# A change to a kernel

A Trainium2 kernel in raw Bass. Each change is traced through the code before it is run; then its result is given, and at the end why.

## The inputs

From the reference program:

~~~python
kernel_name = 'mk_adj_ffn_d1_adj_r2_6334aa'
_drawn_inputs = setup_inputs
def setup_inputs(seed: int=0):
    np.random.seed(seed)
    _w = jnp.asarray
    def _rec_inputs():
        import jax
        import jax.numpy as jnp
        _gk = jax.random.key(seed)
        x = -0.0002422 + 1 * jax.random.normal(jax.random.fold_in(_gk, 1), (32, 256, 512), jnp.float32)
        _w = (1.0 + jnp.arange(256, dtype=jnp.float32)) ** (-0.5)
        _w = _w / _w.mean()
        _pij = jnp.clip(0.03125 * _w[:, None] * _w[None, :], 0.0, 1.0)
        _a = jax.random.uniform(jax.random.fold_in(_gk, 2), (32, 256, 256)) < _pij
        adj = _a.astype(jnp.int32)
        return (x, adj)
    x, adj = _rec_inputs()
    def _L0_gnn_setup():
        import jax, jax.numpy as jnp
        import numpy as np
        IN_DIM = 512
        OUT_DIM = 512
        BATCH = 128
        NUM_OBJS = 100
        key = jax.random.key(seed)
        k1, k2, k3, k4, k5 = jax.random.split(key, 5)
        stdv = 1.0 / np.sqrt(OUT_DIM)
        feature = jax.random.normal(k1, (BATCH, NUM_OBJS, IN_DIM), dtype=jnp.float32)
        graph = jax.random.randint(k2, (BATCH, NUM_OBJS, NUM_OBJS), 0, 2, dtype=jnp.int32)
        weight = jax.random.uniform(k3, (IN_DIM, OUT_DIM), dtype=jnp.float32, minval=-stdv, maxval=stdv)
        wq = jax.random.uniform(k4, (IN_DIM, OUT_DIM), dtype=jnp.float32, minval=-stdv, maxval=stdv)
        wk = jax.random.uniform(k5, (IN_DIM, OUT_DIM), dtype=jnp.float32, minval=-stdv, maxval=stdv)
        return {'feature': feature, 'graph': graph, 'weight': weight, 'wq': wq, 'wk': wk}
    _L0_gnn_all = _L0_gnn_setup()
    _L0_gnn_in = {k: v for k, v in _L0_gnn_all.items() if k in ('weight', 'wq', 'wk')}
    del _L0_gnn_all
    def _L0_ffn_setup():
        import jax, jax.numpy as jnp
        import numpy as np
        CAPACITY_FACTOR = 0.5
        NUM_HEADS = 16
        key = jax.random.key(seed)
        ks = jax.random.split(key, 6)
        B, N, D = (4, 2048, 512)
        s = 1.0 / np.sqrt(D)
        return {'token_inputs': jax.random.normal(ks[0], (B, N, D), jnp.float32), 'Wg': jax.random.normal(ks[1], (D, 1), jnp.float32) * s, 'Wq': jax.random.normal(ks[2], (D, D), jnp.float32) * s, 'Wk': jax.random.normal(ks[3], (D, D), jnp.float32) * s, 'Wv': jax.random.normal(ks[4], (D, D), jnp.float32) * s, 'Wo': jax.random.normal(ks[5], (D, D), jnp.float32) * s}
    _L0_ffn_all = _L0_ffn_setup()
    _L0_ffn_in = {k: v for k, v in _L0_ffn_all.items() if k in ('Wg', 'Wq', 'Wk', 'Wv', 'Wo')}
    del _L0_ffn_all
    return {'x': x, 'adj': adj, 'L0_gnn_weight': _L0_gnn_in['weight'], 'L0_gnn_wq': _L0_gnn_in['wq'], 'L0_gnn_wk': _L0_gnn_in['wk'], 'L0_ffn_Wg': _L0_ffn_in['Wg'], 'L0_ffn_Wq': _L0_ffn_in['Wq'], 'L0_ffn_Wk': _L0_ffn_in['Wk'], 'L0_ffn_Wv': _L0_ffn_in['Wv'], 'L0_ffn_Wo': _L0_ffn_in['Wo']}
def setup_inputs(seed=0):
    import zlib
    import numpy as np
    out = dict(_drawn_inputs(seed))
    spreads = {}
    factors = {}
    for name, (base, spread) in spreads.items():
        noise = np.random.default_rng([zlib.crc32(name.encode()), seed]).standard_normal(out[name].shape)
        drawn = base * np.exp(spread * noise) if base else spread * noise
        out[name] = jnp.asarray(drawn.astype(out[name].dtype))
    for name, factor in factors.items():
        out[name] = (out[name] * factor).astype(out[name].dtype)
    return out
~~~

## The kernel

This version passes the check below. Parts that the changes do not touch are left out, as marked.

~~~python
import math
from contextlib import ExitStack
import concourse.bass as bass
from concourse import mybir
def gnn_then_routed_attention(nc, x, adj_t, gnn_w, gnn_wq_t, gnn_wk_t, gate_w, wq, wk, wv, wo, out):
    fp32, fp16, i32 = mybir.dt.float32, mybir.dt.float16, mybir.dt.int32
    ALU, ACT, AX = mybir.AluOpType, mybir.ActivationFunctionType, mybir.AxisListType
    BATCHES, TOKENS, DIM = x.shape
    P = 128
    TC = TOKENS // P
    KC = DIM // P
    PICKED = TOKENS // 2
    HEADS = 16
    DH = DIM // HEADS
    GROUPS = P // DH
    EPS = 1e-5
    TINY = 2.0 ** -126
    FOLD = 2.0 ** -15
    assert PICKED == P and TC == 2 and KC == 4 and GROUPS == KC
    ctx = ExitStack()
    with ctx:
        def sb(name, shape, dt=fp32):
            return ctx.enter_context(nc.sbuf_tensor(name, shape, dt))
        def sem(name):
            return ctx.enter_context(nc.semaphore(name))
        def pair(name, shape):
            return [sb(f"{name}_hi", shape, fp16), sb(f"{name}_lo", shape, fp16)]
        NW = 7
        w_raw = sb("w_raw", [P, NW - 3, KC * DIM])
        w_split = [pair(f"w{i}", [P, KC, DIM]) for i in range(NW)]
        gnn_qk = pair("gnn_qk", [P, KC, DIM])
# ... lines 32 to 37 left out
        w_scale = sb("w_scale", [P, NW])
# ... lines 39 to 45 left out
        ident16 = sb("ident16", [P, P], fp16)
# ... lines 47 to 51 left out
        x_in = [sb(f"x_in{i}", [P, TC, DIM]) for i in range(2)]
# ... lines 53 to 56 left out
        var_eps = [sb(f"var_eps{i}", [P, TC]) for i in range(2)]
        rstd = [sb(f"rstd{i}", [P, TC]) for i in range(2)]
        xn = sb("xn", [P, TC, DIM])
        xn_t = pair("xn_t", [P, KC, TOKENS])
        xqk_t = pair("xqk_t", [P, KC, TOKENS])
        al_masked = sb("al_masked", [P, TC, TOKENS])
        al_relu = sb("al_relu", [P, TC, TOKENS])
# ... lines 64 to 71 left out
        xn2_s = pair("xn2_s", [P, TC, DIM])
# ... lines 73 to 80 left out
        pick = sb("pick", [P, TC, PICKED], fp16)
# ... lines 82 to 94 left out
        banks = [ctx.enter_context(nc.psum_tensor(f"bank{i}", [P, DIM], fp32)) for i in range(8)]
        S, B = banks[:4], banks[4:]
        ps_xqk = [S[0], S[1]]
        ps_ot = S[2]
        ps_z = S[2]
        ps_pick_t = S[2][:, 0:TOKENS // 2].bitcast(fp16)
        ps_proj = S[3]
        ps_alpha = S[3]
# ... lines 103 to 105 left out
        ps_sel = [B[2], B[3]]
        ps_q, ps_k, ps_v = B[2], B[3], B[0]
        ps_y = [B[1], B[2]]
        ps_xt = [B[3], B[0]]
        ps_msg = [B[1], B[2]]
        ps_o = [B[3], B[0]]
        ps_bound = [B[1], B[1], S[2], S[2]]
        consts_zeroed = sem("consts_zeroed")
        consts_ready = sem("consts_ready")
        w_max_ready = sem("w_max_ready")
# ... lines 116 to 122 left out
        w_scale_ready = sem("w_scale_ready")
        w_hi_ready = sem("w_hi_ready")
        w_lo_ready = sem("w_lo_ready")
        w1_hi_ready = sem("w1_hi_ready")
        qk_psum = sem("qk_psum")
        qk_hi_ready = sem("qk_hi_ready")
        qk_lo_ready = sem("qk_lo_ready")
        unscale_ready = sem("unscale_ready")
        stats1_ready = sem("stats1_ready")
        moments1_ready = sem("moments1_ready")
        var1_ready = sem("var1_ready")
        rstd1_ready = sem("rstd1_ready")
        xn_ready = sem("xn_ready")
# ... lines 136 to 140 left out
        xn2_hi_ready = sem("xn2_hi_ready")
        xn2_lo_ready = sem("xn2_lo_ready")
        xt_psum = sem("xt_psum")
        xt_hi_ready = sem("xt_hi_ready")
        xt_lo_ready = sem("xt_lo_ready")
# ... lines 146 to 156 left out
        y_psum = sem("y_psum")
# ... lines 158 to 168 left out
        pick_ready = sem("pick_ready")
        sel_psum = sem("sel_psum")
        sel_hi_ready = sem("sel_hi_ready")
        sel_lo_ready = sem("sel_lo_ready")
        pick_psum = sem("pick_psum")
# ... lines 174 to 182 left out
        v_lo_ready = sem("v_lo_ready")
# ... lines 184 to 199 left out
        out_psum = sem("out_psum")
        out_ready = sem("out_ready")
        gate_row_loaded = sem("gate_row_loaded")
        w_loaded = [sem(f"w{i}_loaded") for i in range(NW)]
        x_loaded = [sem(f"x_loaded{i}") for i in range(2)]
        adj_loaded = [sem(f"adj_loaded{i}") for i in range(2)]
        out_stored = [sem(f"out_stored{i}") for i in range(2)]
        WGROUPS = [(0, 2), (2, 3), (3, 5), (5, NW)]
# ... lines 208 to 210 left out
        def periods(engine, period):
            period(0, 0, 0, gnn=True, attn=False, tail=False, nxt=True)
            period(1, 0, 1, gnn=True, attn=True, tail=False, nxt=True)
            with engine.Fori(1, BATCHES // 2 - 1) as half:
                period(half * 2, half, 0, gnn=True, attn=True, tail=True, nxt=True)
                period(half * 2 + 1, half, 1, gnn=True, attn=True, tail=True, nxt=True)
            end = BATCHES // 2
            period(BATCHES - 2, end - 1, 0, gnn=True, attn=True, tail=True, nxt=True)
            period(BATCHES - 1, end - 1, 1, gnn=True, attn=True, tail=True, nxt=False)
            period(BATCHES, end, 0, gnn=False, attn=True, tail=True, nxt=False)
            period(BATCHES + 1, end, 1, gnn=False, attn=False, tail=True, nxt=False)
        def first(t):
            return isinstance(t, int) and t == 0
        def slot(half, par, back):
            return (par - back) % 2, half + (par - back) // 2
        block = ctx.enter_context(nc.Block())
        @block.sync
        def _(sp):
            def load_x(b, buf):
                sp.dma_start(x_in[buf][:, :, :], x_view[b]).then_inc(x_loaded[buf], 16)
            def load_adj(b, buf):
                sp.dma_start(adj_in[buf][:, :, :], adj_view[b]).then_inc(adj_loaded[buf], 16)
            def load_w(i, w):
                sp.dma_start(w_raw[:, i % 4, :].rearrange("p (k n) -> p k n", k=KC),
                             w.rearrange("(k p) n -> p k n", p=P)).then_inc(w_loaded[i], 16)
            load_x(0, 0)
            load_w(0, gnn_wq_t)
            load_w(1, gnn_wk_t)
            load_adj(0, 0)
            load_w(2, gnn_w)
            load_x(1, 1)
            load_adj(1, 1)
            sp.dma_start(gate_row[:, :], gate_w.partition_broadcast(P)).then_inc(gate_row_loaded, 16)
            for i, w in ((3, wq), (4, wk), (5, wv), (6, wo)):
                if i >= 4:
                    sp.wait_ge(w_lo_ready, i - 3)
                load_w(i, w)
            def period(t, half, par, gnn, attn, tail, nxt):
                if nxt and attn:
                    sp.wait_ge(x_mid_ready, (t - 1) * TC + TC)
                    load_x(t + 1, slot(half, par, -1)[0])
                if tail:
                    sp.wait_ge(out_ready, (t - 2) * TC + TC)
                    buf = slot(half, par, 2)[0]
                    sp.dma_start(out_view[t - 2], x_mid[buf][:, :, :]).then_inc(out_stored[buf], 16)
                if gnn and not (isinstance(t, int) and t + 2 >= BATCHES):
                    sp.wait_ge(al_masked_ready, t + 1)
                    load_adj(t + 2, slot(half, par, -2)[0])
            periods(sp, period)
            for buf in range(2):
                sp.wait_ge(out_stored[buf], 16 * (BATCHES // 2))
        @block.gpsimd
        def _(pool):
# ... lines 264 to 280 left out
            def inverse_std(n, b, moments_ready, var_ready, rstd_ready):
                pool.wait_ge(moments_ready, b * TC + TC)
                pool.tensor_tensor(var_eps[n][:, :], moments[n][:, :, 1], eps[:, :], ALU.add)\
                    .then_inc(var_ready, 1)
                pool.wait_ge(var_ready, b + 1)
                pool.tensor_tensor(rstd[n][:, :], var_eps[n][:, :], half_neg[:, :], ALU.pow)\
                    .then_inc(rstd_ready, 1)
            inverse_std(0, 0, moments1_ready, var1_ready, rstd1_ready)
            def period(t, half, par, gnn, attn, tail, nxt):
                if attn:
                    inverse_std(1, t - 1, moments2_ready, var2_ready, rstd2_ready)
                    for c in range(TC):
                        pool.wait_ge(xn2_hi_ready, (t - 1) * TC + c + 1)
                        pool.tensor_tensor(xn2_s[1][:, c, :], xn2[:, c, :], xn2_s[0][:, c, :], ALU.subtract)\
                            .then_inc(xn2_lo_ready, 1)
                if nxt:
                    inverse_std(0, t + 1, moments1_ready, var1_ready, rstd1_ready)
            periods(pool, period)
        @block.scalar
        def _(act):
            def high(dst, src, psum_sem, count, done, scale=1.0):
                act.wait_ge(psum_sem, count)
                act.activation(dst, src, ACT.Copy, scale=scale).then_inc(done, 1)
            def weights_high(g):
                lo, up = WGROUPS[g]
                act.wait_ge(w_scale_ready, g + 1)
                for i in range(lo, up):
                    if i != 1:
                        act.activation(w_split[i][0][:, :, :].rearrange("p k n -> p (k n)"), w_raw[:, i % 4, :],
                                       ACT.Copy, scale=w_scale[:, i:i + 1]).then_inc(w_hi_ready, 1)
            def gnn_qk_high(k):
                high(gnn_qk[0][:, k, :], S[k][:, :], qk_psum, k + 1, qk_hi_ready, scale=FOLD)
            weights_high(0)
            for i in range(2):
                high(xn_t[0][:, 2 * i:2 * i + 2, :].rearrange("p k n -> p (k n)"), ps_xt[i][:, :],
                     xt_psum, i + 1, xt_hi_ready)
            gnn_qk_high(0)
            gnn_qk_high(1)
            weights_high(1)
            gnn_qk_high(2)
            gnn_qk_high(3)
            def period(t, half, par, gnn, attn, tail, nxt):
# ... lines 323 to 328 left out
                if attn:
                    for c in range(TC):
                        act.wait_ge(xn2_ready, a * TC + c + 1)
                        act.activation(xn2_s[0][:, c, :], xn2[:, c, :], ACT.Copy).then_inc(xn2_hi_ready, 1)
                    act.wait_ge(z_ready, a * TC + TC)
                    act.activation(z_exp[:, :], z[:, :], ACT.Exp, scale=-1.0).then_inc(z_exp_ready, 1)
                if tail:
                    high(proj[0][:, :], ps_proj[:, :], proj_psum, f + 1, proj_hi_ready, scale=FOLD)
                if gnn:
                    high(xqk_t[0][:, 2:4, :].rearrange("p k n -> p (k n)"), ps_xqk[1][:, :],
                         xqk_psum, g * 2 + 2, xqk_hi_ready)
                if attn:
                    high(pick_t[:, :], ps_pick_t, pick_psum, a + 1, pick_t_ready)
                    high(sel_t[0][:, :, :].rearrange("p k n -> p (k n)"), ps_sel[0][:, :],
                         sel_psum, a * 2 + 1, sel_hi_ready)
                    high(q_t[0][:, :, :].rearrange("p k n -> p (k n)"), ps_q[:, :], q_psum, a + 1, q_hi_ready)
                    high(k_t[0][:, :, :].rearrange("p k n -> p (k n)"), ps_k[:, :], k_psum, a + 1, k_hi_ready)
                if gnn:
                    act.wait_ge(al_bias_ready, g + 1)
                    for c in range(TC):
                        act.activation(al_exp[:, c, :], al_relu[:, c, :], ACT.Exp, bias=al_bias[:, c:c + 1],
                                       scale=unscale_alpha, accum_out=al_sum[:, c:c + 1]).then_inc(al_exp_ready, 1)
                def exponentials(i):
                    act.wait_ge(s_bias_ready, a * GROUPS + i + 1)
                    for j in range(KC):
                        h = 4 * i + j
                        last = act.activation(e[:, i, j, :], ps_scores[i][:, j * P:j * P + P], ACT.Exp,
                                              bias=s_bias[:, h:h + 1], scale=unscale_scores)
                    last.then_inc(e_ready, 1)
                def y_high(c):
                    high(y[0][:, c, :], ps_y[c][:, :], y_psum, g * TC + c + 1, y_hi_ready)
                if first(t):
                    weights_high(2)
                if attn:
                    exponentials(0)
                    exponentials(1)
# ... lines 365 to 370 left out
                    exponentials(3)
                if gnn:
                    y_high(1)
                if nxt:
                    for i in range(2):
                        high(xn_t[0][:, 2 * i:2 * i + 2, :].rearrange("p k n -> p (k n)"), ps_xt[i][:, :],
                             xt_psum, (g + 1) * 2 + i + 1, xt_hi_ready)
                if first(t):
                    weights_high(3)
                if attn:
                    for i in range(GROUPS):
                        high(e_t[0][:, i, :, :].rearrange("p k n -> p (k n)"), ps_et[i][:, :],
# ... lines 383 to 385 left out
        def _(dve):
            def low(dst, src, hi, hi_sem, count, done, scale=None):
                dve.wait_ge(hi_sem, count)
                if scale is None:
                    ins = dve.tensor_tensor(dst, src, hi, ALU.subtract)
                else:
                    ins = dve.scalar_tensor_tensor(out=dst, in0=src, scalar=scale, in1=hi,
                                                   op0=ALU.mult, op1=ALU.subtract)
                ins.then_inc(done, 1)
            def weight_maximum(i):
                dve.wait_ge(w_loaded[i], 16)
                last = dve.tensor_reduce(w_max[:, i:i + 1], w_raw[:, i % 4, :], AX.X, ALU.max,
                                         apply_absolute_value=True)
                if any(i == up - 1 for _, up in WGROUPS):
                    last.then_inc(w_max_ready, 1)
            def weight_scales(g):
                lo, up = WGROUPS[g]
                n = up - lo
                dve.wait_ge(w_top_psum, g + 1)
                dve.tensor_reduce(w_top[0:n, g:g + 1], ps_bound[g][0:n, 0:P], AX.X, ALU.max)\
                    .then_inc(w_top_ready, 1)
                dve.wait_ge(w_top_ready, g + 1)
                dve.tensor_scalar(w_diag[0:n, g, 0:n], ident[0:n, 0:n], w_top[0:n, g:g + 1], None, ALU.mult)\
                    .then_inc(w_diag_ready, 1)
                dve.wait_ge(w_bound_psum, g + 1)
                dve.tensor_scalar(w_bound[:, lo:up], ps_bound[g][:, P:P + n], 1e-30, None, ALU.max)\
                    .then_inc(w_bound_ready, 1)
                dve.wait_ge(w_bound_ready, g + 1)
                dve.tensor_scalar(w_pow[:, lo:up].bitcast(i32), w_bound[:, lo:up].bitcast(i32), 0x7F800000, None,
                                  ALU.bitwise_and).then_inc(w_pow_ready, 1)
                dve.wait_ge(w_pow_ready, g + 1)
                dve.reciprocal(w_rec[:, lo:up], w_pow[:, lo:up]).then_inc(w_rec_ready, 1)
                dve.wait_ge(w_rec_ready, g + 1)
                dve.tensor_scalar(w_scale[:, lo:up], w_rec[:, lo:up], 32.0, None, ALU.mult)\
                    .then_inc(w_scale_ready, 1)
            def weight_low(i, hi_sem, count):
                low(w_split[i][1][:, :, :].rearrange("p k n -> p (k n)"), w_raw[:, i % 4, :],
                    w_split[i][0][:, :, :].rearrange("p k n -> p (k n)"), hi_sem, count, w_lo_ready,
                    scale=w_scale[:, i:i + 1])
            def gnn_qk_low(k):
                low(gnn_qk[1][:, k, :], S[k][:, :], gnn_qk[0][:, k, :], qk_hi_ready, k + 1, qk_lo_ready, scale=FOLD)
            def statistics_of(n, c, src, stats_ready):
                dve.bn_stats(stats[n][:, c, :], src[:, c, :]).then_inc(stats_ready, 1)
            def moments_of(n, moments_ready):
                dve.drain()
                for c in range(TC):
                    dve.bn_aggr(moments[n][:, c, :], stats[n][:, c, :]).then_inc(moments_ready, 1)
            def normalise(n, dst, src, b, rstd_ready, done):
                dve.wait_ge(rstd_ready, b + 1)
                for c in range(TC):
                    dve.tensor_scalar(dst[:, c, :], src[:, c, :], moments[n][:, c, 0:1], rstd[n][:, c:c + 1],
                                      ALU.subtract, ALU.mult).then_inc(done, 1)
            def xt_low(b):
                for i in range(2):
                    low(xn_t[1][:, 2 * i:2 * i + 2, :].rearrange("p k n -> p (k n)"), ps_xt[i][:, :],
                        xn_t[0][:, 2 * i:2 * i + 2, :].rearrange("p k n -> p (k n)"),
                        xt_hi_ready, b * 2 + i + 1, xt_lo_ready)
            dve.wait_ge(x_loaded[0], 16)
            for c in range(TC):
                statistics_of(0, c, x_in[0], stats1_ready)
            moments_of(0, moments1_ready)
            normalise(0, xn, x_in[0], 0, rstd1_ready, xn_ready)
            dve.wait_ge(consts_ready, 5)
            weight_maximum(0)
            weight_maximum(1)
            weight_scales(0)
            dve.wait_ge(w_scale_ready, 1)
            dve.tensor_scalar(w_split[1][0][:, :, :].rearrange("p k n -> p (k n)"), w_raw[:, 1, :],
                              w_scale[:, 1:2], None, ALU.mult).then_inc(w1_hi_ready, 1)
            weight_low(0, w_hi_ready, 1)
            weight_low(1, w1_hi_ready, 1)
            dve.scalar_tensor_tensor(out=unscale[:, 1:2], in0=w_pow[:, 0:1], scalar=1.0 / (1024.0 * FOLD),
                                     in1=w_pow[:, 1:2], op0=ALU.mult, op1=ALU.mult).then_inc(unscale_ready, 1)
            xt_low(0)
            weight_maximum(2)
            gnn_qk_low(0)
            gnn_qk_low(1)
            weight_scales(1)
            dve.wait_ge(w_scale_ready, 2)
            dve.tensor_scalar(unscale[:, 2:3], w_pow[:, 2:3], 1.0 / 32.0, None, ALU.mult).then_inc(unscale_ready, 1)
            weight_low(2, w_hi_ready, 2)
# ... lines 467 to 469 left out
            def period(t, half, par, gnn, attn, tail, nxt):
# ... lines 471 to 570 left out
                    dve.wait_ge(al_relu_ready, g * TC + TC)
                    dve.tensor_scalar(al_bias[:, :], al_max[:, :], unscale_alpha, -1.0, ALU.mult, ALU.mult)\
                        .then_inc(al_bias_ready, 1)
                if first(t):
                    weight_scales(2)
                if attn:
                    dve.wait_ge(scores_psum, a + 1)
                    for i in range(GROUPS):
# ... lines 579 to 597 left out
                if gnn:
                    for c in range(TC):
                        low(y[1][:, c, :], ps_y[c][:, :], y[0][:, c, :], y_hi_ready, g * TC + c + 1, y_lo_ready)
                if nxt:
                    xt_low(g + 1)
                if first(t):
                    weight_maximum(5)
                    weight_maximum(6)
                    weight_scales(3)
                    dve.scalar_tensor_tensor(out=unscale[:, 4:5], in0=w_pow[:, 3:4],
                                             scalar=1.0 / (1024.0 * math.sqrt(DH)), in1=w_pow[:, 4:5],
                                             op0=ALU.mult, op1=ALU.mult).then_inc(unscale_ready, 1)
                    dve.wait_ge(w_scale_ready, 4)
                    dve.scalar_tensor_tensor(out=unscale[:, 6:7], in0=w_pow[:, 5:6], scalar=1.0 / (1024.0 * FOLD),
                                             in1=w_pow[:, 6:7], op0=ALU.mult, op1=ALU.mult).then_inc(unscale_ready, 1)
                    for i in range(3, NW):
                        weight_low(i, w_hi_ready, i)
                    dve.wait_ge(unscale_ready, 4)
                if attn:
                    for i in range(GROUPS):
# ... lines 618 to 624 left out
        def _(pe):
            PASSES = ((0, 0), (0, 1), (1, 0))
            def product(dst, steps, lhs, rhs, passes=range(3)):
                for n in passes:
                    l, r = PASSES[n]
                    for k in range(steps):
                        last = pe.matmul(dst, lhs(l, k), rhs(r, k), start=(n == 0 and k == 0),
                                         stop=(n == 2 and k == steps - 1))
                return last
            def weight_bounds(g):
                lo, up = WGROUPS[g]
                n = up - lo
                pe.wait_ge(w_max_ready, g + 1)
                pe.transpose(ps_bound[g][0:n, 0:P], w_max[:, lo:up], ident[:, :]).then_inc(w_top_psum, 1)
                pe.wait_ge(w_diag_ready, g + 1)
                pe.matmul(ps_bound[g][:, P:P + n], ones[0:n, :], w_diag[0:n, g, 0:n], start=True, stop=True)\
                    .then_inc(w_bound_psum, 1)
            def transpose_x(b):
                pe.wait_ge(xn_ready, b * TC + TC)
                for i in range(2):
                    for k in (2 * i, 2 * i + 1):
                        for c in range(TC):
                            at = (k % 2) * TOKENS + c * P
                            last = pe.transpose(ps_xt[i][:, at:at + P], xn[:, c, k * P:k * P + P], ident[:, :])
                    last.then_inc(xt_psum, 1)
            pe.wait_ge(consts_ready, 5)
            transpose_x(0)
            weight_bounds(0)
            def gnn_qk_product(k, passes):
                return product(S[k][:, :], KC, lambda p, o: w_split[0][p][:, o, k * P:k * P + P],
                               lambda p, o: w_split[1][p][:, o, :], passes)
            pe.wait_ge(w_hi_ready, 1)
            pe.wait_ge(w1_hi_ready, 1)
            for k in range(KC):
                gnn_qk_product(k, range(1))
            pe.wait_ge(w_lo_ready, 2)
            for k in range(KC):
                gnn_qk_product(k, range(1, 3)).then_inc(qk_psum, 1)
                if k == 1:
                    weight_bounds(1)
            pe.wait_ge(qk_lo_ready, KC)
            def xqk(j):
                return product(ps_xqk[j // 2][:, (j % 2) * TOKENS:(j % 2 + 1) * TOKENS], KC,
                               lambda p, k: gnn_qk[p][:, k, j * P:j * P + P], lambda p, k: xn_t[p][:, k, :])
            def head_scores(tiles, groups):
                for j in tiles:
                    for n, (l, r) in enumerate(PASSES):
                        for i in groups:
                            rows = slice(i * DH, i * DH + DH)
                            last = pe.matmul(ps_scores[i][:, j * P:j * P + P], q_t[l][rows, j, :], k_t[r][rows, j, :],
                                             start=(n == 0), stop=(n == 2))
                return last
            def project(passes):
                return product(ps_proj[:, :], KC, lambda p, k: o_t[p][:, k, :],
                               lambda p, k: w_split[6][p][:, k, :], passes)
            def gnn_values(m, passes):
                return product(ps_y[m][:, :], KC, lambda p, k: xn_t[p][:, k, m * P:m * P + P],
                               lambda p, k: w_split[2][p][:, k, :], passes)
            def scores_t(m):
                return product(ps_alpha[:, m * TOKENS:(m + 1) * TOKENS], KC,
                               lambda p, k: xn_t[p][:, k, m * P:m * P + P], lambda p, k: xqk_t[p][:, k, :])
            def period(t, half, par, gnn, attn, tail, nxt):
                g, a, f = t, t - 1, t - 2
                if gnn:
                    pe.wait_ge(xt_lo_ready, g * 2 + 2)
                    xqk(0)
                if tail:
                    pe.wait_ge(o_norm_ready, f * 2 + 2)
                    for k in range(KC):
                        last = pe.transpose(ps_ot[:, k * P:k * P + P],
                                            o_norm[:, :, :].rearrange("p h d -> p (h d)")[:, k * P:k * P + P],
                                            ident[:, :])
                    last.then_inc(ot_psum, 1)
                if gnn:
                    xqk(1).then_inc(xqk_psum, 1)
                    xqk(2)
                if tail:
                    pe.wait_ge(ot_lo_ready, f + 1)
                    project(range(2))
                if attn:
                    pe.wait_ge(z_ready, a * TC + TC)
                    for c in range(TC):
                        last = pe.transpose(ps_z[:, c * P:c * P + P], z[:, c:c + 1].to_broadcast([P, P]), ident[:, :])
                    last.then_inc(z_psum, 1)
                if tail:
                    project((2,)).then_inc(proj_psum, 1)
                if gnn:
                    xqk(3).then_inc(xqk_psum, 1)
                if tail:
                    pe.wait_ge(proj_lo_ready, f + 1)
                    for c in range(TC):
                        for p in range(2):
                            last = pe.matmul(ps_out[c][:, :], pick_t[:, c * P:c * P + P], proj[p][:, :],
                                             start=(p == 0), stop=(p == 1))
                        last.then_inc(out_psum, 1)
                if attn:
                    pe.wait_ge(pick_ready, a * TC + TC)
                    for c in range(TC):
                        last = pe.transpose(ps_pick_t[:, c * P:c * P + P], pick[:, c, :], ident16[:, :])
                    last.then_inc(pick_psum, 1)
                    pe.wait_ge(xn2_lo_ready, a * TC + TC)
                    for p in range(2):
                        for k in range(KC):
                            for c in range(TC):
                                last = pe.matmul(ps_sel[p][:, k * P:k * P + P], xn2_s[p][:, c, k * P:k * P + P],
                                                 pick[:, c, :], start=(c == 0), stop=(c == TC - 1))
                        last.then_inc(sel_psum, 1)
                if gnn:
                    pe.wait_ge(xqk_lo_ready, g * 2 + 2)
                    scores_t(0)
                if attn:
                    pe.wait_ge(sel_hi_ready, a + 1)
                    pe.wait_ge(sel_lo_ready, a + 1)
                    if isinstance(t, int) and t == 1:
                        pe.wait_ge(w_lo_ready, NW)
                    for w, ps, done in ((3, ps_q, q_psum), (4, ps_k, k_psum)):
                        for j in range(KC):
                            last = product(ps[:, j * P:j * P + P], KC, lambda p, k: w_split[w][p][:, k, j * P:j * P + P],
                                           lambda p, k: sel_t[p][:, k, :])
                        last.then_inc(done, 1)
                if gnn:
                    scores_t(1).then_inc(alpha_psum, 1)
                    if tail:
                        pe.wait_ge(out_ready, f * TC + TC)
                    if first(t):
                        pe.wait_ge(w_lo_ready, 3)
                    gnn_values(0, range(1))
                if attn:
                    pe.wait_ge(q_lo_ready, a + 1)
                    pe.wait_ge(k_lo_ready, a + 1)
# ... lines 755 to 758 left out
                    head_scores(range(2), (GROUPS - 1,))
                    last = head_scores(range(2, KC), range(GROUPS))
                    last.then_inc(scores_psum, 1)
                    if tail:
                        pe.wait_ge(out_ready, f * TC + 1)
                    product(ps_v[:, :], KC, lambda p, k: sel_t[p][:, k, :], lambda p, k: w_split[5][p][:, k, :])\
                        .then_inc(v_psum, 1)
                if gnn:
                    gnn_values(0, range(1, 3)).then_inc(y_psum, 1)
                    gnn_values(1, range(3)).then_inc(y_psum, 1)
                if first(t):
                    weight_bounds(2)
                if nxt:
                    if attn:
                        pe.wait_ge(v_lo_ready, a + 1)
                    transpose_x(g + 1)
                if attn:
                    for i in range(GROUPS):
                        pe.wait_ge(e_ready, a * GROUPS + i + 1)
                        for j in range(KC):
                            last = pe.transpose(ps_et[i][:, j * P:j * P + P], e[:, i, j, :], ident[:, :])
                        last.then_inc(et_psum, 1)
                if gnn:
                    pe.wait_ge(y_lo_ready, g * TC + TC)
                    pe.wait_ge(alpha_lo_ready, g * TC + TC)
                    for c in range(TC):
                        product(ps_msg[c][:, :], TC, lambda p, m: alpha[p][:, m, c * P:c * P + P],
                                lambda p, m: y[p][:, m, :]).then_inc(msg_psum, 1)
                if first(t):
                    weight_bounds(3)
                if attn:
                    pe.wait_ge(et_lo_ready, a * GROUPS + GROUPS)
                    pe.wait_ge(v_lo_ready, a + 1)
                    if nxt:
                        pe.wait_ge(xt_lo_ready, (g + 1) * 2 + 2)
                    for i in range(2):
                        for h in range(8 * i, 8 * i + 8):
                            at = (h - 8 * i) * (DH + 1)
                            last = product(ps_o[i][:, at:at + DH + 1], 1,
                                           lambda p, k: e_t[p][:, h % GROUPS, h // GROUPS, :],
                                           lambda p, k: v[p][:, h, :])
                        last.then_inc(o_psum, 1)
            periods(pe, period)
_NAMES = ["x", "adj_t", "gnn_w", "gnn_wq_t", "gnn_wk_t", "gate_w", "wq", "wk", "wv", "wo"]
def kernel(x, adj, L0_gnn_weight, L0_gnn_wq, L0_gnn_wk, L0_ffn_Wg, L0_ffn_Wq, L0_ffn_Wk, L0_ffn_Wv, L0_ffn_Wo):
    import numpy as _np
# ... lines 805 to 814 left out
    for name, a in zip(_NAMES, given):
        a = _np.ascontiguousarray(a)
        arrays[f"in_{name}"] = a
        args.append(nc.dram_tensor(f"in_{name}", a.shape, _mybir.dt.from_np(a.dtype), kind="ExternalInput").ap())
    args.append(nc.dram_tensor("out_0", given[0].shape, _mybir.dt.float32, kind="ExternalOutput").ap())
# ... lines 820 to 823 left out
~~~

## The check

Each version is built for the chip and then run in the instruction-level simulator with its race detector on. The run must end, and the outputs must be finite and agree with the reference within bounds. A version can fail by a data race, a semaphore race, a deadlock, NaN or inf, wrong values, a read of memory that it has not written, or a refusal by the build. The simulator fills memory that was never written with NaN and refuses most reads of bytes that still belong to an earlier tile. The race detector takes semaphore waits and drains, with what follows from them, as order. Queue order serves between TensorE's matmuls and transposes, except in the row-tile case below; on another engine it does not order a compute instruction's write after an earlier compute instruction's read, whatever the distance. It also counts as data races, when nothing orders them, two engines on one PSUM bank and 32-partition quadrant, reads included; two matmuls from different row tiles of one tiling mode into one bank and quadrant; and two Pool instructions in which different Q7 cores both read or both write the same 16 partitions, the cores being counted from each operand's start partition. A wait on an engine's compute instruction covers its earlier compute instructions. Most reads of SBUF or PSUM bytes last written under another tensor's name are refused, padding included.

## Change 1, to the kernel above

~~~diff
--- before.py
+++ after.py
@@ -57,7 +57,7 @@
         var_eps = [sb(f"var_eps{i}", [P, TC]) for i in range(2)]
         rstd = [sb(f"rstd{i}", [P, TC]) for i in range(2)]
         xn = sb("xn", [P, TC, DIM])
-        xn_t = pair("xn_t", [P, KC, TOKENS])
+        xn_t = [pair(f"xn_t{i}", [P, KC, TOKENS]) for i in range(2)]
         xqk_t = pair("xqk_t", [P, KC, TOKENS])
         al_masked = sb("al_masked", [P, TC, TOKENS])
         al_relu = sb("al_relu", [P, TC, TOKENS])
@@ -106,10 +106,10 @@
         ps_sel = [B[2], B[3]]
         ps_q, ps_k, ps_v = B[2], B[3], B[0]
         ps_y = [B[1], B[2]]
-        ps_xt = [B[3], B[0]]
+        ps_xt = [B[0], B[1]]
         ps_msg = [B[1], B[2]]
         ps_o = [B[3], B[0]]
-        ps_bound = [B[1], B[1], S[2], S[2]]
+        ps_bound = [B[2], B[2], S[2], S[2]]
         consts_zeroed = sem("consts_zeroed")
         consts_ready = sem("consts_ready")
         w_max_ready = sem("w_max_ready")
@@ -124,6 +124,8 @@
         w_hi_ready = sem("w_hi_ready")
         w_lo_ready = sem("w_lo_ready")
         w1_hi_ready = sem("w1_hi_ready")
+        w_scaled_ready = sem("w_scaled_ready")
+        w_low_by_pool = sem("w_low_by_pool")
         qk_psum = sem("qk_psum")
         qk_hi_ready = sem("qk_hi_ready")
         qk_lo_ready = sem("qk_lo_ready")
@@ -221,6 +223,8 @@
             period(BATCHES + 1, end, 1, gnn=False, attn=False, tail=True, nxt=False)
         def first(t):
             return isinstance(t, int) and t == 0
+        def second(t):
+            return isinstance(t, int) and t == 1
         def slot(half, par, back):
             return (par - back) % 2, half + (par - back) // 2
         block = ctx.enter_context(nc.Block())
@@ -233,9 +237,9 @@
             def load_w(i, w):
                 sp.dma_start(w_raw[:, i % 4, :].rearrange("p (k n) -> p k n", k=KC),
                              w.rearrange("(k p) n -> p k n", p=P)).then_inc(w_loaded[i], 16)
-            load_x(0, 0)
             load_w(0, gnn_wq_t)
             load_w(1, gnn_wk_t)
+            load_x(0, 0)
             load_adj(0, 0)
             load_w(2, gnn_w)
             load_x(1, 1)
@@ -286,6 +290,11 @@
                 pool.tensor_tensor(rstd[n][:, :], var_eps[n][:, :], half_neg[:, :], ALU.pow)\
                     .then_inc(rstd_ready, 1)
             inverse_std(0, 0, moments1_ready, var1_ready, rstd1_ready)
+            def weight_low(i):
+                pool.wait_ge(w_hi_ready, i)
+                pool.tensor_tensor(w_split[i][1][:, :, :].rearrange("p k n -> p (k n)"), w_raw[:, i % 4, :],
+                                   w_split[i][0][:, :, :].rearrange("p k n -> p (k n)"), ALU.subtract)\
+                    .then_inc(w_low_by_pool, 1)
             def period(t, half, par, gnn, attn, tail, nxt):
                 if attn:
                     inverse_std(1, t - 1, moments2_ready, var2_ready, rstd2_ready)
@@ -295,28 +304,38 @@
                             .then_inc(xn2_lo_ready, 1)
                 if nxt:
                     inverse_std(0, t + 1, moments1_ready, var1_ready, rstd1_ready)
+                if first(t):
+                    weight_low(3)
+                    weight_low(4)
+                if second(t):
+                    weight_low(5)
+                    weight_low(6)
             periods(pool, period)
         @block.scalar
         def _(act):
             def high(dst, src, psum_sem, count, done, scale=1.0):
                 act.wait_ge(psum_sem, count)
                 act.activation(dst, src, ACT.Copy, scale=scale).then_inc(done, 1)
-            def weights_high(g):
-                lo, up = WGROUPS[g]
+            def weight_high(i, g):
                 act.wait_ge(w_scale_ready, g + 1)
-                for i in range(lo, up):
-                    if i != 1:
-                        act.activation(w_split[i][0][:, :, :].rearrange("p k n -> p (k n)"), w_raw[:, i % 4, :],
-                                       ACT.Copy, scale=w_scale[:, i:i + 1]).then_inc(w_hi_ready, 1)
+                act.activation(w_split[i][0][:, :, :].rearrange("p k n -> p (k n)"), w_raw[:, i % 4, :],
+                               ACT.Copy, scale=w_scale[:, i:i + 1]).then_inc(w_hi_ready, 1)
+            def weight_scaled_and_high(i, g):
+                act.wait_ge(w_scale_ready, g + 1)
+                act.activation(w_raw[:, i % 4, :], w_raw[:, i % 4, :], ACT.Copy, scale=w_scale[:, i:i + 1])\
+                    .then_inc(w_scaled_ready, 1)
+                act.wait_ge(w_scaled_ready, i - 2)
+                act.activation(w_split[i][0][:, :, :].rearrange("p k n -> p (k n)"), w_raw[:, i % 4, :],
+                               ACT.Copy).then_inc(w_hi_ready, 1)
             def gnn_qk_high(k):
                 high(gnn_qk[0][:, k, :], S[k][:, :], qk_psum, k + 1, qk_hi_ready, scale=FOLD)
-            weights_high(0)
+            weight_high(0, 0)
+            gnn_qk_high(0)
             for i in range(2):
-                high(xn_t[0][:, 2 * i:2 * i + 2, :].rearrange("p k n -> p (k n)"), ps_xt[i][:, :],
+                high(xn_t[0][0][:, 2 * i:2 * i + 2, :].rearrange("p k n -> p (k n)"), ps_xt[i][:, :],
                      xt_psum, i + 1, xt_hi_ready)
-            gnn_qk_high(0)
             gnn_qk_high(1)
-            weights_high(1)
+            weight_high(2, 1)
             gnn_qk_high(2)
             gnn_qk_high(3)
             def period(t, half, par, gnn, attn, tail, nxt):
@@ -338,11 +357,17 @@
                     high(xqk_t[0][:, 2:4, :].rearrange("p k n -> p (k n)"), ps_xqk[1][:, :],
                          xqk_psum, g * 2 + 2, xqk_hi_ready)
                 if attn:
+                    if tail:
+                        act.wait_ge(out_psum, f * TC + TC)
                     high(pick_t[:, :], ps_pick_t, pick_psum, a + 1, pick_t_ready)
                     high(sel_t[0][:, :, :].rearrange("p k n -> p (k n)"), ps_sel[0][:, :],
                          sel_psum, a * 2 + 1, sel_hi_ready)
                     high(q_t[0][:, :, :].rearrange("p k n -> p (k n)"), ps_q[:, :], q_psum, a + 1, q_hi_ready)
                     high(k_t[0][:, :, :].rearrange("p k n -> p (k n)"), ps_k[:, :], k_psum, a + 1, k_hi_ready)
+                if nxt:
+                    for i in range(2):
+                        high(xn_t[1 - par][0][:, 2 * i:2 * i + 2, :].rearrange("p k n -> p (k n)"), ps_xt[i][:, :],
+                             xt_psum, (g + 1) * 2 + i + 1, xt_hi_ready)
                 if gnn:
                     act.wait_ge(al_bias_ready, g + 1)
                     for c in range(TC):
@@ -357,8 +382,6 @@
                     last.then_inc(e_ready, 1)
                 def y_high(c):
                     high(y[0][:, c, :], ps_y[c][:, :], y_psum, g * TC + c + 1, y_hi_ready)
-                if first(t):
-                    weights_high(2)
                 if attn:
                     exponentials(0)
                     exponentials(1)
@@ -371,12 +394,12 @@
                     exponentials(3)
                 if gnn:
                     y_high(1)
-                if nxt:
-                    for i in range(2):
-                        high(xn_t[0][:, 2 * i:2 * i + 2, :].rearrange("p k n -> p (k n)"), ps_xt[i][:, :],
-                             xt_psum, (g + 1) * 2 + i + 1, xt_hi_ready)
                 if first(t):
-                    weights_high(3)
+                    for i in (3, 4):
+                        weight_scaled_and_high(i, 2)
+                if first(t):
+                    for i in (5, 6):
+                        weight_scaled_and_high(i, 3)
                 if attn:
                     for i in range(GROUPS):
                         high(e_t[0][:, i, :, :].rearrange("p k n -> p (k n)"), ps_et[i][:, :],
@@ -435,16 +458,11 @@
                 for c in range(TC):
                     dve.tensor_scalar(dst[:, c, :], src[:, c, :], moments[n][:, c, 0:1], rstd[n][:, c:c + 1],
                                       ALU.subtract, ALU.mult).then_inc(done, 1)
-            def xt_low(b):
+            def xt_low(b, buf):
                 for i in range(2):
-                    low(xn_t[1][:, 2 * i:2 * i + 2, :].rearrange("p k n -> p (k n)"), ps_xt[i][:, :],
-                        xn_t[0][:, 2 * i:2 * i + 2, :].rearrange("p k n -> p (k n)"),
+                    low(xn_t[buf][1][:, 2 * i:2 * i + 2, :].rearrange("p k n -> p (k n)"), ps_xt[i][:, :],
+                        xn_t[buf][0][:, 2 * i:2 * i + 2, :].rearrange("p k n -> p (k n)"),
                         xt_hi_ready, b * 2 + i + 1, xt_lo_ready)
-            dve.wait_ge(x_loaded[0], 16)
-            for c in range(TC):
-                statistics_of(0, c, x_in[0], stats1_ready)
-            moments_of(0, moments1_ready)
-            normalise(0, xn, x_in[0], 0, rstd1_ready, xn_ready)
             dve.wait_ge(consts_ready, 5)
             weight_maximum(0)
             weight_maximum(1)
@@ -456,9 +474,14 @@
             weight_low(1, w1_hi_ready, 1)
             dve.scalar_tensor_tensor(out=unscale[:, 1:2], in0=w_pow[:, 0:1], scalar=1.0 / (1024.0 * FOLD),
                                      in1=w_pow[:, 1:2], op0=ALU.mult, op1=ALU.mult).then_inc(unscale_ready, 1)
-            xt_low(0)
+            dve.wait_ge(x_loaded[0], 16)
+            for c in range(TC):
+                statistics_of(0, c, x_in[0], stats1_ready)
+            moments_of(0, moments1_ready)
+            normalise(0, xn, x_in[0], 0, rstd1_ready, xn_ready)
             weight_maximum(2)
             gnn_qk_low(0)
+            xt_low(0, 0)
             gnn_qk_low(1)
             weight_scales(1)
             dve.wait_ge(w_scale_ready, 2)
@@ -571,8 +594,8 @@
                     dve.wait_ge(al_relu_ready, g * TC + TC)
                     dve.tensor_scalar(al_bias[:, :], al_max[:, :], unscale_alpha, -1.0, ALU.mult, ALU.mult)\
                         .then_inc(al_bias_ready, 1)
-                if first(t):
-                    weight_scales(2)
+                if nxt:
+                    xt_low(g + 1, 1 - par)
                 if attn:
                     dve.wait_ge(scores_psum, a + 1)
                     for i in range(GROUPS):
@@ -598,8 +621,8 @@
                 if gnn:
                     for c in range(TC):
                         low(y[1][:, c, :], ps_y[c][:, :], y[0][:, c, :], y_hi_ready, g * TC + c + 1, y_lo_ready)
-                if nxt:
-                    xt_low(g + 1)
+                if first(t):
+                    weight_scales(2)
                 if first(t):
                     weight_maximum(5)
                     weight_maximum(6)
@@ -610,8 +633,6 @@
                     dve.wait_ge(w_scale_ready, 4)
                     dve.scalar_tensor_tensor(out=unscale[:, 6:7], in0=w_pow[:, 5:6], scalar=1.0 / (1024.0 * FOLD),
                                              in1=w_pow[:, 6:7], op0=ALU.mult, op1=ALU.mult).then_inc(unscale_ready, 1)
-                    for i in range(3, NW):
-                        weight_low(i, w_hi_ready, i)
                     dve.wait_ge(unscale_ready, 4)
                 if attn:
                     for i in range(GROUPS):
@@ -648,7 +669,6 @@
                             last = pe.transpose(ps_xt[i][:, at:at + P], xn[:, c, k * P:k * P + P], ident[:, :])
                     last.then_inc(xt_psum, 1)
             pe.wait_ge(consts_ready, 5)
-            transpose_x(0)
             weight_bounds(0)
             def gnn_qk_product(k, passes):
                 return product(S[k][:, :], KC, lambda p, o: w_split[0][p][:, o, k * P:k * P + P],
@@ -660,12 +680,11 @@
             pe.wait_ge(w_lo_ready, 2)
             for k in range(KC):
                 gnn_qk_product(k, range(1, 3)).then_inc(qk_psum, 1)
+                if k == 0:
+                    transpose_x(0)
                 if k == 1:
                     weight_bounds(1)
             pe.wait_ge(qk_lo_ready, KC)
-            def xqk(j):
-                return product(ps_xqk[j // 2][:, (j % 2) * TOKENS:(j % 2 + 1) * TOKENS], KC,
-                               lambda p, k: gnn_qk[p][:, k, j * P:j * P + P], lambda p, k: xn_t[p][:, k, :])
             def head_scores(tiles, groups):
                 for j in tiles:
                     for n, (l, r) in enumerate(PASSES):
@@ -677,14 +696,15 @@
             def project(passes):
                 return product(ps_proj[:, :], KC, lambda p, k: o_t[p][:, k, :],
                                lambda p, k: w_split[6][p][:, k, :], passes)
-            def gnn_values(m, passes):
-                return product(ps_y[m][:, :], KC, lambda p, k: xn_t[p][:, k, m * P:m * P + P],
-                               lambda p, k: w_split[2][p][:, k, :], passes)
-            def scores_t(m):
-                return product(ps_alpha[:, m * TOKENS:(m + 1) * TOKENS], KC,
-                               lambda p, k: xn_t[p][:, k, m * P:m * P + P], lambda p, k: xqk_t[p][:, k, :])
             def period(t, half, par, gnn, attn, tail, nxt):
                 g, a, f = t, t - 1, t - 2
+                x_t = xn_t[par]
+                def xqk(j):
+                    return product(ps_xqk[j // 2][:, (j % 2) * TOKENS:(j % 2 + 1) * TOKENS], KC,
+                                   lambda p, k: gnn_qk[p][:, k, j * P:j * P + P], lambda p, k: x_t[p][:, k, :])
+                def scores_t(m):
+                    return product(ps_alpha[:, m * TOKENS:(m + 1) * TOKENS], KC,
+                                   lambda p, k: x_t[p][:, k, m * P:m * P + P], lambda p, k: xqk_t[p][:, k, :])
                 if gnn:
                     pe.wait_ge(xt_lo_ready, g * 2 + 2)
                     xqk(0)
@@ -700,6 +720,8 @@
                     xqk(2)
                 if tail:
                     pe.wait_ge(ot_lo_ready, f + 1)
+                    if isinstance(t, int):
+                        pe.wait_ge(w_low_by_pool, 4)
                     project(range(2))
                 if attn:
                     pe.wait_ge(z_ready, a * TC + TC)
@@ -710,6 +732,19 @@
                     project((2,)).then_inc(proj_psum, 1)
                 if gnn:
                     xqk(3).then_inc(xqk_psum, 1)
+                def pick_part(p):
+                    for k in range(KC):
+                        for c in range(TC):
+                            last = pe.matmul(ps_sel[p][:, k * P:k * P + P], xn2_s[p][:, c, k * P:k * P + P],
+                                             pick[:, c, :], start=(c == 0), stop=(c == TC - 1))
+                    last.then_inc(sel_psum, 1)
+                if attn:
+                    pe.wait_ge(pick_ready, a * TC + TC)
+                    for c in range(TC):
+                        last = pe.transpose(ps_pick_t[:, c * P:c * P + P], pick[:, c, :], ident16[:, :])
+                    last.then_inc(pick_psum, 1)
+                    pe.wait_ge(xn2_hi_ready, a * TC + TC)
+                    pick_part(0)
                 if tail:
                     pe.wait_ge(proj_lo_ready, f + 1)
                     for c in range(TC):
@@ -718,37 +753,27 @@
                                              start=(p == 0), stop=(p == 1))
                         last.then_inc(out_psum, 1)
                 if attn:
-                    pe.wait_ge(pick_ready, a * TC + TC)
-                    for c in range(TC):
-                        last = pe.transpose(ps_pick_t[:, c * P:c * P + P], pick[:, c, :], ident16[:, :])
-                    last.then_inc(pick_psum, 1)
                     pe.wait_ge(xn2_lo_ready, a * TC + TC)
-                    for p in range(2):
-                        for k in range(KC):
-                            for c in range(TC):
-                                last = pe.matmul(ps_sel[p][:, k * P:k * P + P], xn2_s[p][:, c, k * P:k * P + P],
-                                                 pick[:, c, :], start=(c == 0), stop=(c == TC - 1))
-                        last.then_inc(sel_psum, 1)
+                    pick_part(1)
                 if gnn:
                     pe.wait_ge(xqk_lo_ready, g * 2 + 2)
                     scores_t(0)
                 if attn:
                     pe.wait_ge(sel_hi_ready, a + 1)
                     pe.wait_ge(sel_lo_ready, a + 1)
-                    if isinstance(t, int) and t == 1:
-                        pe.wait_ge(w_lo_ready, NW)
                     for w, ps, done in ((3, ps_q, q_psum), (4, ps_k, k_psum)):
+                        if second(t):
+                            pe.wait_ge(w_low_by_pool, w - 2)
                         for j in range(KC):
                             last = product(ps[:, j * P:j * P + P], KC, lambda p, k: w_split[w][p][:, k, j * P:j * P + P],
                                            lambda p, k: sel_t[p][:, k, :])
                         last.then_inc(done, 1)
                 if gnn:
                     scores_t(1).then_inc(alpha_psum, 1)
+                if nxt:
                     if tail:
                         pe.wait_ge(out_ready, f * TC + TC)
-                    if first(t):
-                        pe.wait_ge(w_lo_ready, 3)
-                    gnn_values(0, range(1))
+                    transpose_x(g + 1)
                 if attn:
                     pe.wait_ge(q_lo_ready, a + 1)
                     pe.wait_ge(k_lo_ready, a + 1)
@@ -759,19 +784,24 @@
                     head_scores(range(2), (GROUPS - 1,))
                     last = head_scores(range(2, KC), range(GROUPS))
                     last.then_inc(scores_psum, 1)
-                    if tail:
-                        pe.wait_ge(out_ready, f * TC + 1)
+                    if nxt:
+                        pe.wait_ge(xt_lo_ready, (g + 1) * 2 + 1)
+                    elif tail:
+                        pe.wait_ge(out_ready, f * TC + TC)
+                    if second(t):
+                        pe.wait_ge(w_low_by_pool, 3)
                     product(ps_v[:, :], KC, lambda p, k: sel_t[p][:, k, :], lambda p, k: w_split[5][p][:, k, :])\
                         .then_inc(v_psum, 1)
                 if gnn:
-                    gnn_values(0, range(1, 3)).then_inc(y_psum, 1)
-                    gnn_values(1, range(3)).then_inc(y_psum, 1)
+                    if first(t):
+                        pe.wait_ge(w_lo_ready, 3)
+                    if nxt:
+                        pe.wait_ge(xt_lo_ready, (g + 1) * 2 + 2)
+                    for m in range(TC):
+                        product(ps_y[m][:, :], KC, lambda p, k: x_t[p][:, k, m * P:m * P + P],
+                                lambda p, k: w_split[2][p][:, k, :]).then_inc(y_psum, 1)
                 if first(t):
                     weight_bounds(2)
-                if nxt:
-                    if attn:
-                        pe.wait_ge(v_lo_ready, a + 1)
-                    transpose_x(g + 1)
                 if attn:
                     for i in range(GROUPS):
                         pe.wait_ge(e_ready, a * GROUPS + i + 1)
@@ -789,8 +819,6 @@
                 if attn:
                     pe.wait_ge(et_lo_ready, a * GROUPS + GROUPS)
                     pe.wait_ge(v_lo_ready, a + 1)
-                    if nxt:
-                        pe.wait_ge(xt_lo_ready, (g + 1) * 2 + 2)
                     for i in range(2):
                         for h in range(8 * i, 8 * i + 8):
                             at = (h - 8 * i) * (DH + 1)
~~~

### Trace

1. Hunks, in order.
- `xn_t` becomes two fp16 pairs, `xn_t0`, `xn_t1`.
- `ps_xt` moves to B[0], B[1]; `ps_bound[0..1]` to B[2].
- New semaphores `w_scaled_ready`, `w_low_by_pool`; helper `second`.
- SP: `load_x(0, 0)` moves after weights 0 and 1.
- Pool: `weight_low(3,4)` in period 0, `weight_low(5,6)` in period 1.
- ACT: weights 3 to 6 are scaled in place in `w_raw`; xt highs move up and write `xn_t[1 - par]`; a new `out_psum` wait.
- DVE: statistics move after the weight work; `xt_low` moves up; `weight_scales(2)` moves down; lows 3 to 6 are removed.
- PE: `transpose_x(0)` moves into the qk loop; the pick transposes and `pick_part(0)` move before the out matmuls; `transpose_x(g + 1)` moves up; waits change.

2. Preamble: is there a cycle? PE waits for `w_lo_ready` 2, runs qk k=0, then `transpose_x(0)` waits for `xn_ready` 2. DVE runs `normalise` after both lows and needs only Pool's `rstd1_ready`. ACT runs `gnn_qk_high(0)`, xt highs, `gnn_qk_high(1)`; DVE runs the matching lows in the same order. `weight_bounds(1)` needs `w_max_ready` 2 from `weight_maximum(2)`, which comes before `gnn_qk_low(0)`. Every wait has an earlier producer.

3. Preamble banks. `weight_bounds(0)` uses B[2] and the transposes use B[0], B[1], so they are disjoint. `weight_bounds(1)` rewrites B[2] after PE's `w_lo_ready` 2, which follows DVE's reads in `weight_scales(0)`. That order holds.

4. `w_raw` slot reloads. SP has `wait_ge(w_lo_ready, i - 3)`: weight 4 needs 1, weight 5 needs 2, weight 6 needs 3. DVE still gives three increments (`weight_low` 0, 1, 2), so slots 0, 1, 2 are free when reloaded.

5. In-place scaling. ACT increments `w_scaled_ready` to 1..4 and waits `i - 2` = 1..4 for i = 3..6, which matches. The write to `w_raw` follows `w_scale_ready` g+1, which follows the maxima that read the slot. `w_hi_ready` counts weight 0 → 1, 2 → 2, 3 → 3 up to 6 → 6, so Pool's `wait_ge(w_hi_ready, i)` is exact. Pool's operands are all SBUF and start at partition 0; an fp32 minus fp16 subtract on Pool is the form of the `xn2_s[1]` line. Each core keeps its own 16 partitions.

6. Period 0 cycle? PE `transpose_x(1)` needs `xn_ready` 4 from DVE's `normalise` of batch 1, which is in the omitted lines 471 to 570 or 579 to 597. In the printed order DVE's new `xt_low(1, 1)` stands at the end of the first omitted block. If the normalise stands in the second block, DVE waits on `xt_hi_ready` while PE waits on `xn_ready`. The deciding lines are left out.

7. Period 1 cycle through Pool. Pool runs `weight_low(5)` after `inverse_std(0, 2)`, which needs DVE's `moments1_ready` for batch 2. PE waits `w_low_by_pool` 3 before `ps_v`, after `transpose_x(2)`, which itself depends on that `inverse_std`. `w_hi_ready` 5 and 6 come from ACT's period 0. No printed cycle arises.

8. `w_low_by_pool` waits. q needs 1, k needs 2, v needs 3, `project` needs 4. `tail` first holds at t = 2, where `period(half * 2, ...)` is inside `Fori(1, 15)`, so `isinstance(t, int)` is false and the wait for 4 is not emitted. It appears first at t = 30. Is the read of `w_split[6][1]` at t = 2, pass (0, 1) of `project(range(2))`, ordered otherwise?

9. PE's waits before that read at t = 2 are `xt_lo_ready` 6, `o_norm_ready` 2 and `ot_lo_ready` 1. These trace back to DVE and ACT work on batch 0 and batch 2, which depends on Pool's `rstd1_ready` for batch 2 and on `w_low_by_pool` 3 through `v_psum`. All of these Pool instructions precede `weight_low(6)`. Pool's next increments are `var2_ready` and `rstd2_ready` in period 2, inside `inverse_std(1, 1, ...)`. A wait on these would cover `weight_low(6)`.

10. Does `ot_lo_ready` 1 come after DVE's `wait_ge(rstd2_ready, 2)`? It is a DVE `low` in the omitted period head. ACT's printed order puts the `xn2_s[0]` copy after lines 323 to 328, and PE's order is the ot transposes, `project`, then the z transposes. The ot high is not among the printed ACT lines, so it lies in lines 323 to 328 or another omitted block. DVE's placing of the `xn2` normalise against the ot low is left out. In the printed lines, PE's first wait that descends from period-2 Pool work is `z_ready`, after `project(range(2))`. The removed `pe.wait_ge(w_lo_ready, NW)` at t = 1 covered weight 6, and no printed line replaces it for t = 2. By the printed lines Pool's write and PE's read of `w6_lo` are unordered.

11. `pick_t`. The out matmuls of batch f read `pick_t`; ACT now waits `out_psum` f·2+2 before overwriting it, so that hazard is closed. `ps_pick_t` shares S[2] with `ps_z`; `pick_ready` descends from the z reads and still precedes the transposes.

12. `pick_part(0)` writes B[2] earlier. B[2] was `ps_msg[1]` in the period before; `xn2_hi_ready` and `pick_ready` descend from `xn2`, which the message evacuation feeds. `ps_out` is defined in omitted lines; the `out_ready` waits before `ps_v` (B[0]) and `ps_y[0]` (B[1]) in the earlier version point to B[0], B[1]. `pick_part(1)` writes B[3], `ps_o[0]`, after `o_norm_ready`.

13. `transpose_x(g + 1)` writes B[0], B[1] after `out_ready` f·2+2. At t = 1 no tail exists: B[1] held `ps_msg[0]` of batch 0, covered by `xn2_lo_ready`. `ps_v` waits `xt_lo_ready` (g+1)·2+1 for B[0], and `ps_y[0]` waits +2 for B[1]. At t = 31, `nxt` is false and `out_ready` covers both. `ps_y[1]` is B[2], `ps_q`, covered by `q_lo_ready`.

14. `xn_t[1 - par]` is written while PE reads `xn_t[par]`. Its earlier readers on PE are the matmuls of period t−1, which the `xt_psum` wait covers. Growth is 4 KiB per partition, and the total cannot be formed from the printed lines.

15. Weighing. The build may refuse only for space, which is not shown. A deadlock by step 6 rests on unseen lines. The printed fault is the missing wait at t = 2: PE reads `w_split[6][1]`, written by Pool's `weight_low(6)`, with no printed order between them. The Pool subtract starts in the middle of period 1, so it will probably have finished and the values be present, which makes a race report likelier than an unwritten read. An omitted DVE order could close it. The forecast is a data race on `w6_lo`.

Verdict before the run: it fails with a data race (chance of passing: 36 in 100).

### Result

The version failed with a data race.

~~~text
RaceCondition: Single-core race (core 0)
READ(w6_lo) without proper synchronization with prior op WRITE(w6_lo) which is Pool instruction #31, but this READ is only synchronized with Pool instructions through #30.
Prior Instruction I-200 :  PL TensorTensor wait:S[w_hi_ready]>=6 out=[dt.float16@w6_lo_set:[[2048, 128], [1, 2048]]] in=[dt.float32@w_raw_set+4096:[[8192, 128], [1, 2048]], dt.float16@w6_hi_set:[[2048, 128], [1, 2048]]] op=AluOpType.subtract  update:S[w_low_by_pool]++1
Current Instruction I-2275 :  PE Matmult out=[dt.float32@bank3_set:[[512, 128], [1, 512]]] in=[dt.float16@w6_lo_set:[[2048, 128], [1, 512]], dt.float16@o_t_hi_set:[[512, 128], [1, 128]]] start_tensor_calc=False stop_tensor_calc=False tile_size=(128, 128) tile_position=(0, 0) 
~~~

## Trying a fix

Steps 8 to 10 found it. Pool instruction #31 (I-200) is `weight_low(6)`; PE's I-2275 is `project`'s pass (0, 1) into `bank3`, covered only through #30. Wait 4 can also be emitted inside `Fori`; dropping its guard supplies that where the weight is read.

~~~diff
--- before.py
+++ after.py
@@ -721,6 +721,5 @@
                 if tail:
                     pe.wait_ge(ot_lo_ready, f + 1)
-                    if isinstance(t, int):
-                        pe.wait_ge(w_low_by_pool, 4)
+                    pe.wait_ge(w_low_by_pool, 4)
                     project(range(2))
                 if attn:
~~~

At t = 2 PE now waits for Pool's fourth increment, so `weight_low(6)` precedes every pass of `project`. Pool reaches that increment in period 1 and needs nothing of PE's period 2, so no cycle arises; the count stays 4 and later waits pass. The remaining risk is a fault after the first `project`, such as the earlier `pick_part(0)` or the moved `transpose_x`, whose banks rest partly on left-out lines. A pass is likelier than not. Chance of passing: 83 in 100.

The patched version passed the check.

The run confirms that with the wait emitted at t = 2 no race remains and the moved lines pass together; no hunk was tested alone, and the patched version was not run on a chip. The patch cures the fault and gives up no part of the change. The wait repeats in each later period though its count stays met; one wait for 4 at the end of PE's period 1 is another place.

## Why change 1 failed

The rule comes from the Trainium skill, Trainium Architecture — The Big Picture: engines run in parallel and are ordered only by semaphores. Before the change DVE wrote this low half, and `pe.wait_ge(w_lo_ready, NW)` at t = 1 covered every later `project`. A chip is exposed too: a late Pool subtract lets PE read stale `w6_lo` (not run).

The trace in hindsight. Step 8 found the wait missing inside `Fori`, and step 10 found that no printed line replaces `pe.wait_ge(w_lo_ready, NW)`.

Step 10 left open that an omitted DVE order could give cover; the message settles that PE had none from period-2 Pool work. Step 6's possible deadlock rested on left-out lines, step 12 inferred the banks of `ps_out`, and step 14 could not total the space. The patched version keeps all of those lines, so none of these is a fault under the check.

To carry over. When a one-time producer moves to another engine and its wait is guarded by `isinstance(t, int)`, find the first period that reads the buffer and check whether it is emitted inside `Fori`, where the guard is false. Also list what the removed wait used to cover.
